# A change to a kernel

A Trainium2 kernel in raw Bass. Each change is traced through the code before it is run; then its result is given, and at the end why.

## The inputs

The reference program's inputs, by name, type and shape:

~~~text
L0_attn_x: float32 [16, 256, 128]
L0_attn_W: float32 [128, 384]
L0_attn_b: float32 [384]
L0_ffn_gamma_light: float32 [128]
L0_ffn_wq_light: float32 [128, 512]
L0_ffn_wkv_light: float32 [128, 1024]
L0_ffn_wo_light: float32 [512, 128]
L0_ffn_q_routing_token: float32 [128]
L0_ffn_kv_routing_token: float32 [128]
L0_ffn_gamma_heavy: float32 [128]
L0_ffn_wq_heavy: float32 [128, 512]
L0_ffn_wkv_heavy: float32 [1024, 128]
L0_ffn_wo_heavy: float32 [512, 128]
L0_c: float32 [16, 128]
L0_wmod: float32 [128, 768]
~~~

## The kernel

This version passes the check below. Parts that the changes do not touch are left out, as marked.

~~~python
from contextlib import ExitStack
import numpy as np
import concourse.bass as bass
from concourse import mybir
from concourse.alu_op_type import AluOpType as ALU
ACT = mybir.ActivationFunctionType
AX = mybir.AxisListType
F32 = mybir.dt.float32
F32R = mybir.dt.float32r
P = 128
B, N, D = 16, 256, 128
C = N // P
HEADS, DH = 8, 64
HID = HEADS * DH
# ... lines 15 to 21 left out
PAIRS = B // 2
def at_least(eng, sem, value):
    if isinstance(value, int) and value <= 0:
        return
    eng.wait_ge(sem, value)
def run_stages(eng, stages, units, first, last, extra=None):
    def step(p, k):
        for lag, f in stages:
            q, kk = p + (k - lag) // units, (k - lag) % units
            if isinstance(p, int) and not 0 <= q < PAIRS:
                continue
            f(q, kk)
        if extra is not None:
            extra(p, k)
    deepest = max(lag for lag, _ in stages)
    tail = -(-deepest // units)
    for p in range(first):
        for k in range(units):
            step(p, k)
    with eng.Fori(first, last) as p:
        for k in range(units):
            step(p, k)
    for p in range(last, PAIRS + tail):
        for k in range(units):
            step(p, k)
def adaln_routed_attention(nc, x, w_attn, b_attn, gamma_l, wq_l, wkv_l, wo_l, q_tok, kv_tok,
                           gamma_h, wq_h, wkv_h, wo_h, c, wmod, out):
    with ExitStack() as ctx:
# ... lines 50 to 53 left out
        ps = [ctx.enter_context(nc.psum_tensor(f"bank{i}", [P, 512], F32)) for i in range(8)]
# ... lines 55 to 81 left out
        VH_w = [sb(f"VH_w_{s}", [P, HID], F32R) for s in ("hi", "lo")]
# ... lines 83 to 85 left out
        R = 2 * B
# ... lines 87 to 101 left out
        selT = sb("selT", [P, 2, C, R])
# ... lines 103 to 161 left out
        xt = [[sb(f"xt{i}{s}", [P, N], F32R) for s in ("hi", "lo")] for i in two]
        xh = [sb(f"xh{i}", [P, C, D]) for i in two]
        U = [[sb(f"U{i}{s}", [P, HEADS, N], F32R) for s in ("hi", "lo")] for i in two]
        V = [sb(f"V{i}", [P, C, HID]) for i in two]
# ... lines 166 to 189 left out
        a = {n: sem("a_" + n) for n in (
            "xl", "hp", "hT", "qkp", "vp", "qkT", "v", "Sp", "sm", "nmx", "p", "PTp", "PT", "Op", "ri",
            "ao", "x1", "st", "mv", "ve", "rs", "nm", "hn", "hm", "h2", "ss", "ssc", "rn", "s4", "S", "xh",
            "xhd0", "xhd1", "xp", "xhi", "xlo")}
        r = {n: sem("r_" + n) for n in (
            "Sd", "Sp", "rows", "smax", "m", "t", "e", "ln", "na", "tf", "sc", "top", "left", "w1", "w", "selp",
            "selT", "cum", "pp", "pos")}
        lt = {n: sem("l_" + n) for n in (
            "xt0", "xt1", "up", "vp", "hi", "lo", "v", "Sp", "mx", "p", "ri", "pn", "PTp", "PT", "Op", "oT", "outp", "fin", "x")}
        hv = {n: sem("h_" + n) for n in (
            "xt0", "xt1", "G", "xqp", "xq", "gtp", "gt", "tp", "thi", "tlo", "vp", "v", "Sp", "mx", "p", "ri", "pn",
            "PTp", "PT", "Op", "oT", "outp", "rt", "scp", "fin", "ob", "out0", "out1")}
        block = ctx.enter_context(nc.Block())
        CD_FIRST = 8 * (PAIRS - 1) - CD_ITERS
        TOP_FIRST = CD_FIRST + CD_ITERS + 2
        def b_par(k):
            return k // 4
# ... lines 207 to 213 left out
        def _(sp):
# ... lines 215 to 228 left out
            with sp.Fori(0, PAIRS) as p:
# ... lines 230 to 234 left out
            def load_light(p, k):
                b = 2 * p + k
                at_least(sp, lt["Sp"], 4 * (b - 1))
                sp.dma_start(xt[k][0][:, :].bitcast(F32), XT_hi[:, b, :].bitcast(F32)).then_inc(lt[f"xt{k}"], 16)
                sp.dma_start(xt[k][1][:, :].bitcast(F32), XT_lo[:, b, :].bitcast(F32)).then_inc(lt[f"xt{k}"], 16)
            for k in range(2):
                load_light(0, k)
            with sp.Fori(1, PAIRS) as p:
# ... lines 243 to 245 left out
            for k in range(2):
                sp.wait_ge(a[f"xhd{k}"], 16 * PAIRS)
            def load_heavy(p, k):
                b = 2 * p + k
                at_least(sp, hv["vp"], 2 * (b - 1))
                at_least(sp, hv["xqp"], b - 1)
                sp.dma_start(xt[k][0][:, :].bitcast(F32), XT_hi[:, b, :].bitcast(F32)).then_inc(hv[f"xt{k}"], 16)
                sp.dma_start(xt[k][1][:, :].bitcast(F32), XT_lo[:, b, :].bitcast(F32)).then_inc(hv[f"xt{k}"], 16)
                sp.dma_start(xh[k][:, :, :].rearrange("p c d -> p (c d)"), xh_dram[b]).then_inc(hv[f"xt{k}"], 16)
# ... lines 255 to 261 left out
            with sp.Fori(2, PAIRS) as p:
# ... lines 263 to 265 left out
            for p in range(PAIRS - 2, PAIRS):
                for k in range(2):
                    store(p, k)
            for k in range(2):
                sp.wait_ge(hv[f"out{k}"], 16 * PAIRS)
        @block.gpsimd
        def _(pool):
# ... lines 273 to 288 left out
                               fill=MASKED, base=0, channel_multiplier=1).then_inc(g_tab, 1)
            pool.memset(log_k[0:B, :], float(np.log(np.float32(K_Q)))).then_inc(g_tab, 1)
            for n, (lo, hi) in enumerate(((0, 4 * C), (4 * C, B * C))):
                pool.wait_ge(ve1_done, n + 1)
                pool.tensor_tensor(rs1[:, lo:hi], ve1[:, lo:hi], neg_half[:, lo:hi], ALU.pow).then_inc(rs1_done, 1)
            def residual(p, k):
                b = 2 * p + k
                pool.wait_ge(a["ao"], 2 * b + 2)
                pool.tensor_tensor(X[:, b], X[:, b], ao[k][:, :, :], ALU.add).then_inc(a["x1"], 1)
            def ln2_rstd(p, k):
                pool.wait_ge(a["ve"], 2 * p + k + 1)
                at_least(pool, a["hn"], 2 * (2 * p + k - 1))
                pool.tensor_tensor(rs2[k][:, :], ve2[k][:, :], neg_half[:, 0:C], ALU.pow).then_inc(a["rs"], 1)
            def modulate(p, k):
                b = 2 * p + k
                pool.wait_ge(a["hn"], 2 * b + 2)
                if isinstance(b, int) and b == 0:
                    pool.wait_ge(mod_in, 16)
                pool.tensor_tensor(hm[k][:, :, :], hn[k][:, :, :],
                                   mod_bc[:, b, 1:2, :].broadcast_to([P, C, D]), ALU.mult).then_inc(a["hm"], 1)
                pool.wait_ge(a["hm"], b + 1)
                at_least(pool, a["ss"], 2 * (b - 1))
                at_least(pool, a["xh"], 2 * (b - 1))
                pool.tensor_tensor(h2[k][:, :, :], hm[k][:, :, :],
                                   mod_bc[:, b, 2:3, :].broadcast_to([P, C, D]), ALU.add).then_inc(a["h2"], 1)
            def rms(p, k):
                pool.wait_ge(a["ssc"], 2 * p + k + 1)
                at_least(pool, a["xh"], 2 * (2 * p + k - 1))
                pool.tensor_tensor(rn[k][:, :], ssc[k][:, :], neg_half[:, 0:C], ALU.pow).then_inc(a["rn"], 1)
            run_stages(pool, [(4, residual), (5, modulate), (4, ln2_rstd), (6, rms)], 2, 5, PAIRS)
            pool.wait_ge(a["xlo"], B)
            def normalise(p, k):
                g = 8 * p + k
                pool.wait_ge(lt["ri"], g + 1)
                q = pr[k % 4][:, :].rearrange("p (h t) -> p h t", h=4)
                pool.tensor_tensor(q, q, rinv[k % 4][:, :, None].broadcast_to([P, 4, P]), ALU.mult)\
                    .then_inc(lt["pn"], 1)
            def add_light(p, k):
                if k % 2 == 0:
                    return
                b, w = 2 * p + k // 4, k % 4 // 2
                pool.wait_ge(lt["fin"], 2 * b + w + 1)
                pool.tensor_tensor(X[:, b, w, :], X[:, b, w, :], tmp[w][:, 0, :], ALU.add).then_inc(lt["x"], 1)
            run_stages(pool, [(5, normalise), (9, add_light)], 8, 3, PAIRS)
            def normalise_h(p, k):
                g = 8 * p + k
                pool.wait_ge(hv["ri"], g + 1)
                q = pr[k % 4][:, :].rearrange("p (h t) -> p h t", h=2)
                pool.tensor_tensor(q, q, rinv[k % 4][:, 0:2, None].broadcast_to([P, 2, N]), ALU.mult)\
                    .then_inc(hv["pn"], 1)
            def add_heavy(p, k):
                if k % 4 != 3:
                    return
                b = 2 * p + k // 4
                pool.wait_ge(hv["fin"], 2 * b + 2)
# ... lines 344 to 350 stand in the diff
            act.dma_start(c_sb[:, :], c).then_inc(c_in, 16)
            act.dma_start(wmod_sb[:, :], wmod).then_inc(wmod_in, 16)
            act.dma_start(w_at[:, :], w_attn).then_inc(w_at_in, 16)
            act.dma_start(gam_col[:, 0:1], gamma_l.rearrange("(p a) -> p a", a=1)).then_inc(col_in, 16)
            act.dma_start(gam_col[:, 1:2], gamma_h.rearrange("(p a) -> p a", a=1)).then_inc(col_in, 16)
            act.dma_start(wq_raw[:, 0, :], wq_l).then_inc(wl_in, 16)
            act.dma_start(wkv_raw[:, :], wkv_l).then_inc(wl_in, 16)
            act.dma_start(wq_raw[:, 1, :], wq_h).then_inc(wh_in, 16)
            kv_rows = wkv_h.rearrange("(q i t m) d -> i t m q d", i=2, t=2, m=DH)
            for i in range(2):
                act.dma_start(wk_hT[i * DH:(i + 1) * DH, :, :], kv_rows[i, 0]).then_inc(wh_in, 16)
                act.dma_start(wv_hT[i * DH:(i + 1) * DH, :, :], kv_rows[i, 1]).then_inc(wh_in, 16)
            act.dma_start(wo_l_sb[:, :, :], wo_l.rearrange("(q p) d -> p q d", p=P)).then_inc(wo_in, 16)
            act.dma_start(wo_h_sb[:, :, :], wo_h.rearrange("(q p) d -> p q d", p=P)).then_inc(wo_in, 16)
            act.wait_ge(c_in, 16)
            act.activation(c_e[:, :], c_sb[:, :], ACT.Exp, scale=-1.0).then_inc(c_exp, 1)
            act.wait_ge(w_small, 2)
            act.wait_ge(col_sb, 2)
            rs1_bc = rs1[:, :].rearrange("p (b c) -> p b c", c=C)
            nm1_bc = nm1[:, :].rearrange("p (b c) -> p b c", c=C)
            def ln1(p, k):
                b = 2 * p + k
                if isinstance(b, int):
                    act.wait_ge(nm1_done, 1 if b < 4 else 2)
                at_least(act, a["hp"], b - 1)
                for i in range(C):
                    act.activation(xl[k][:, i, :], X[:, b, i, :], ACT.Identity, bias=nm1_bc[:, b, i:i + 1],
                                   scale=rs1_bc[:, b, i:i + 1]).then_inc(a["xl"], 1)
            def h_evac(p, k):
                b = 2 * p + k
                act.wait_ge(a["hp"], b + 1)
                at_least(act, a["vp"], b - 1)
                act.activation(hT[k][:, :], ps[0][:, 0:N], ACT.Identity, bias=modT[:, 0, bass.ds(b, 1)],
                               scale=modT[:, 1, bass.ds(b, 1)]).then_inc(a["hT"], 1)
            def ln2(p, k):
                b = 2 * p + k
                act.wait_ge(a["nm"], b + 1)
                at_least(act, a["hm"], b - 1)
                for i in range(C):
                    act.activation(hn[k][:, i, :], X[:, b, i, :], ACT.Identity, bias=nm2[k][:, i:i + 1],
                                   scale=rs2[k][:, i:i + 1]).then_inc(a["hn"], 1)
            def w_evac(p, k):
                n = 2 * p + k - 1
                if isinstance(n, int) and n in TRANSPOSED:
                    act.wait_ge(w_ps, n + 1)
                    dst = (wqT[:, 0], wkT[:, :, :], wqT[:, 1])[TRANSPOSED.index(n)]
                    act.activation(dst, ps[7][:, :].rearrange("p (q d) -> p q d", q=4), ACT.Copy).then_inc(w_tr, 1)
            def qk_evac(p, k):
                b = 2 * p + k
                act.wait_ge(a["qkp"], b + 1)
                at_least(act, a["Sp"], b - 1)
                act.activation(qT[k][:, :], ps[2][:, 0:N], ACT.Identity, bias=bq_sc[:, :], scale=ATTN_SCALE)\
                    .then_inc(a["qkT"], 1)
                act.activation(kT[k][:, :], ps[2][:, N:2 * N], ACT.Identity, bias=b_col[:, 1:2]).then_inc(a["qkT"], 1)
            def exps_a(p, k):
# ... lines 406 to 413 left out
            def pt_evac_a(p, k):
                b = 2 * p + k
                act.wait_ge(a["PTp"], b + 1)
                at_least(act, a["Op"], b - 1)
# ... lines 418 to 430 left out
            run_stages(act, [(2, qk_evac), (1, h_evac), (6, squares), (3, exps_a), (5, ln2), (0, ln1), (3, pt_evac_a),
                             (7, xt_hi)], 2, 5, PAIRS, extra=w_evac)
# ... lines 433 to 439 left out
            def u_hi(p, k):
                b, j = 2 * p + k // 4, k % 4
                act.wait_ge(lt["up"], 4 * b + j + 1)
                act.activation(U[b_par(k)][0][:, 2 * j:2 * j + 2, :], ps[j == 1][:, :].rearrange("p (h t) -> p h t", h=2),
                               ACT.Copy).then_inc(lt["hi"], 1)
            def v_evac_l(p, k):
# ... lines 446 to 448 left out
                act.wait_ge(lt["vp"], 2 * b + w + 1)
                at_least(act, lt["Op"], 4 * (b - 2) + 2 * (w + 1))
                act.activation(V[b_par(k)][:, w, :], ps[1][:, :], ACT.Copy).then_inc(lt["v"], 1)
            def o_evac(p, k):
                g, b, j = 8 * p + k, 2 * p + k // 4, k % 4
                w, half = j // 2, j % 2
                act.wait_ge(lt["Op"], g + 1)
                at_least(act, lt["outp"], 2 * b + w - 1)
                act.activation(oT[w][:, 2 * half:2 * half + 2, :],
                               ps[6][:, 0:2 * P].rearrange("p (q t) -> p q t", q=2), ACT.Copy).then_inc(lt["oT"], 1)
            def exps(p, k):
                g = 8 * p + k
                act.wait_ge(lt["mx"], g + 1)
                at_least(act, lt["PTp"], g - 3)
                for i in range(4):
                    act.activation(pr[k % 4][:, i * P:(i + 1) * P], ps[2 + k % 2][:, i * P:(i + 1) * P], ACT.Exp,
                                   bias=nmx[k % 4][:, i:i + 1],
                                   accum_out=sums[k % 4][:, i:i + 1]).then_inc(lt["p"], 1)
            def cd_act(p, k):
                u = 8 * p + k
                if not isinstance(p, int) or CD_FIRST <= u < CD_FIRST + CD_ITERS:
                    cd_sums(u - CD_FIRST)
                elif u == CD_FIRST + CD_ITERS + 1:
                    act.wait_ge(r["tf"], 1)
                    act.activation(score[:, :], cd_t[:, :], ACT.Exp).then_inc(r["sc"], 1)
            run_stages(act, [(7, o_evac), (1, v_evac_l), (0, u_hi), (0, cd_act), (3, exps)], 8, 3, PAIRS - 1)
            def xq_evac(p, k):
                if k % 4:
                    return
                b = 2 * p + k // 4
                act.wait_ge(hv["xqp"], b + 1)
                act.activation(xq[b_par(k)][:, :], ps[7][:, 0:NQ], ACT.Copy).then_inc(hv["xq"], 1)
            def gt_evac(p, k):
                if k % 4:
                    return
                b = 2 * p + k // 4
                act.wait_ge(hv["gtp"], b + 1)
                act.activation(GT[b_par(k)][:, :, :], ps[7][:, P:3 * P].rearrange("p (c t) -> p c t", c=C),
                               ACT.Copy).then_inc(hv["gt"], 1)
            def t_hi(p, k):
                g, j = 8 * p + k, k % 4
                act.wait_ge(hv["tp"], g + 1)
                act.activation(U[b_par(k)][0][:, 2 * j:2 * j + 2, 0:NQ],
                               ps[0][:, 0:2 * NQ].rearrange("p (h t) -> p h t", h=2), ACT.Copy).then_inc(hv["thi"], 1)
            def exps_h(p, k):
                g = 8 * p + k
                act.wait_ge(hv["mx"], g + 1)
                at_least(act, hv["PTp"], g - 3)
                for i in range(2):
                    act.activation(pr[k % 4][:, i * N:(i + 1) * N], ps[2 + k % 2][:, i * N:(i + 1) * N], ACT.Exp,
                                   bias=nmx[k % 4][:, i:i + 1],
                                   accum_out=sums[k % 4][:, i:i + 1]).then_inc(hv["p"], 1)
            def rt_evac(p, k):
                if k % 4 != 3:
                    return
                b = 2 * p + k // 4
                act.wait_ge(hv["outp"], b + 1)
                act.activation(rt[b_par(k)][:, :], ps[7][:, 0:D], ACT.Copy).then_inc(hv["rt"], 1)
            def pt_evac_h(p, k):
                g = 8 * p + k
                act.wait_ge(hv["PTp"], g + 1)
                at_least(act, hv["Op"], g - 1)
# ... lines 511 to 517 stand in the diff
            def triple(out, weights, moving, start=True, stop=True):
                pe.matmul(out, weights[1], moving[0], start=start, stop=False)
                pe.matmul(out, weights[0], moving[1], start=False, stop=False)
                return pe.matmul(out, weights[0], moving[0], start=False, stop=stop)
            pe.wait_ge(g_tab, 1)
            pe.wait_ge(c_act, 1)
            pe.transpose(ps[4][:, 0:B], c_s[:, :], ident[0:B, 0:B]).then_inc(cT_ps, 1)
            pe.wait_ge(cT_sb, 1)
            pe.wait_ge(wmod_in, 16)
            for j in range(2):
                mm = pe.matmul(ps[7][:, j * B:(j + 1) * B], wmod_sb[:, j * D:(j + 1) * D], cT[:, :],
                               start=True, stop=True)
            mm.then_inc(col_ps, 1)
            pe.matmul(ps[5][0:B, :], cT[:, :], wmod_sb[:, 2 * D:6 * D], start=True, stop=True).then_inc(row_ps, 1)
            pe.wait_ge(w_at_in, 16)
            def w_piece(p, k):
                n = 2 * p + k
                if not isinstance(n, int) or n >= len(W_PIECES):
                    return
                if n == 0:
                    pe.wait_ge(col_sb, 2)
                    pe.wait_ge(wl_in, 32)
                else:
                    pe.wait_ge(*evacuated(n - 1))
                if n == 4:
                    pe.wait_ge(wh_in, 80)
                what, light = W_PIECES[n].split()[0], "light" in W_PIECES[n]
                for q in range(4):
                    o = ps[7][:, q * P:(q + 1) * P]
                    if what == "wv":
                        mm = pe.transpose(o, wv_hT[:, q, :], ident[:, :])
                    elif what in ("wq", "wk"):
                        src = wkv_raw[:, 0:HID] if what == "wk" else wq_raw[:, 0 if light else 1, :]
                        mm = pe.transpose(o, src[:, q * P:(q + 1) * P], ident[:, :])
                    else:
                        r0 = DH * (what == "odd")
                        if light:
                            mm = pe.matmul(o, wkT[r0:r0 + DH, q, :], wqT[r0:r0 + DH, 0, q, :], start=True, stop=True)
                        else:
                            mm = pe.matmul(o, wqT[r0:r0 + DH, 1, q, :], wk_hT[r0:r0 + DH, q, :], start=True, stop=True)
                mm.then_inc(w_ps, 1)
            def h_transpose(p, k):
                b = 2 * p + k
                pe.wait_ge(a["xl"], 2 * b + 2)
                at_least(pe, a["hT"], b)
                for i in range(C):
                    mm = pe.transpose(ps[0][:, i * P:(i + 1) * P], xl[k][:, i, :], ident[:, :])
                mm.then_inc(a["hp"], 1)
            def query_key(p, k):
                b = 2 * p + k
                pe.wait_ge(a["hT"], b + 1)
                at_least(pe, a["qkT"], 2 * b)
                pe.matmul(ps[2][:, 0:N], w_at[:, 0:D], hT[k][:, :], start=True, stop=True)
                pe.matmul(ps[2][:, N:2 * N], w_at[:, D:2 * D], hT[k][:, :], start=True, stop=True).then_inc(a["qkp"], 1)
            def value_a(p, k):
# ... lines 573 to 577 left out
                mm.then_inc(a["vp"], 1)
# ... lines 579 to 591 left out
            def values_a(p, k):
# ... lines 593 to 598 left out
                pe.matmul(ps[6][:, P:2 * P], pta[k][:, 2 * P:3 * P], va[k][:, 1, :], start=False, stop=True)\
                    .then_inc(a["Op"], 1)
# ... lines 601 to 607 left out
            run_stages(pe, [(0, h_transpose), (2, value_a), (3, values_a), (1, scores_a), (0, query_key), (6, x_transpose),
                            (2, p_transpose_a)], 2, 5, PAIRS, extra=w_piece)
# ... lines 610 to 618 left out
            def project(p, k):
# ... lines 620 to 624 left out
                for i in range(2):
                    mm = triple(ps[j == 1][:, i * N:(i + 1) * N], [u[:, 2 * j + i, :] for u in U_w],
                                (XT_hi[:, b, :], XT_lo[:, b, :]))
                mm.then_inc(lt["up"], 1)
            def project_v(p, k):
                b, w, par = 2 * p + k // 4, k % 4 - 2, b_par(k)
# ... lines 631 to 636 left out
                pe.wait_ge(lt[f"xt{par}"], 32 * (p + 1))
                triple(ps[1][:, :], [t[:, w * P:(w + 1) * P] for t in xt[par]],
                       [v[:, :] for v in V_w]).then_inc(lt["vp"], 1)
            def scores(p, k):
                g, b, j, par = 8 * p + k, 2 * p + k // 4, k % 4, b_par(k)
# ... lines 642 to 644 left out
                triple(ps[2 + k % 2][:, :].rearrange("p (h t) -> p h t", h=4),
                       [t[:, w * P:(w + 1) * P] for t in xt[par]],
                       [u[:, 4 * half:4 * half + 4, w * P:(w + 1) * P] for u in U[par]]).then_inc(lt["Sp"], 1)
# ... lines 648 to 654 left out
            def values(p, k):
                g, b, j, par = 8 * p + k, 2 * p + k // 4, k % 4, b_par(k)
# ... lines 657 to 660 left out
                for q in range(2):
                    for i in range(2):
                        h = 4 * half + 2 * q + i
                        mm = pe.matmul(ps[6][i * DH:(i + 1) * DH, q * P:(q + 1) * P],
                                       V[par][:, w, h * DH:(h + 1) * DH],
                                       pt[k % 2][:, (2 * q + i) * P:(2 * q + i + 1) * P], start=True, stop=True)
                mm.then_inc(lt["Op"], 1)
            def out_light(p, k):
                if k % 2 == 0:
                    return
                g, b, w = 8 * p + k, 2 * p + k // 4, k % 4 // 2
                pe.wait_ge(lt["oT"], g + 1)
                at_least(pe, lt["fin"], 2 * b + w)
                for q in range(4):
                    mm = pe.matmul(ps[7][:, 0:D], oT[w][:, q, :], wo_l_sb[:, q, :], start=(q == 0), stop=(q == 3))
                mm.then_inc(lt["outp"], 1)
            run_stages(pe, [(3, scores), (0, project), (8, out_light), (5, p_transpose), (6, values), (0, project_v)],
                       8, 3, PAIRS - 1)
            pe.wait_ge(r["w"], 2)
            pe.wait_ge(lt["fin"], 2 * B)
            for n in range(2):
                for i in range(C):
                    mm = pe.transpose(ps[7][:, (n * C + i) * R:(n * C + i + 1) * R], wsel[:, n, i * P:(i + 1) * P],
                                      ident[0:R, 0:R])
            mm.then_inc(r["selp"], 1)
            pe.wait_ge(r["selT"], 1)
            pe.matmul(ps[7][:, 0:B], tri[:, :], selT[:, 1, 0, 0:B], start=True, stop=True)
            pe.matmul(ps[7][:, B:2 * B], tri[:, :], selT[:, 1, 1, 0:B], start=True, stop=False)
            pe.matmul(ps[7][:, B:2 * B], ones[:, :], selT[:, 1, 0, 0:B], start=False, stop=True).then_inc(r["cum"], 1)
            pe.wait_ge(r["pp"], 1)
            pe.wait_ge(lt["lo"], 4 * B)
            pe.wait_ge(lt["v"], 2 * B)
            pe.wait_ge(lt["p"], 32 * PAIRS)
            pe.wait_ge(lt["PT"], 8 * PAIRS)
            pe.wait_ge(lt["oT"], 8 * PAIRS)
            def gather(p, k):
                if k % 4:
                    return
                b, par = 2 * p + k // 4, b_par(k)
                pe.wait_ge(hv["G"], 2 * b + 2)
                pe.wait_ge(hv[f"xt{par}"], 48 * (p + 1))
                at_least(pe, hv["gt"], b - 1)
                for i in range(C):
                    mm = pe.matmul(ps[7][:, 0:NQ], xh[par][:, i, :], G[par][:, i, :], start=(i == 0), stop=(i == C - 1))
                mm.then_inc(hv["xqp"], 1)
            def g_transpose(p, k):
                if k % 4:
                    return
                b, par = 2 * p + k // 4, b_par(k)
                at_least(pe, hv["fin"], 2 * (b - 1))
                for i in range(C):
                    mm = pe.transpose(ps[7][:, P + i * P:P + (i + 1) * P], G[par][:, i, :], ident[:, :])
                mm.then_inc(hv["gtp"], 1)
            def project_h(p, k):
                g, b, j, par = 8 * p + k, 2 * p + k // 4, k % 4, b_par(k)
                pe.wait_ge(hv["xq"], b + 1)
                at_least(pe, hv["tlo"], g)
                for i in range(2):
# ... lines 719 to 729 stand in the diff
                at_least(pe, hv["p"], 2 * (g - 1))
                for i in range(2):
                    mm = triple(ps[2 + k % 2][:, i * N:(i + 1) * N], [u[:, 2 * j + i, 0:NQ] for u in U[par]],
                                (XT_hi[:, b, :], XT_lo[:, b, :]))
                mm.then_inc(hv["Sp"], 1)
            def p_transpose_h(p, k):
                g = 8 * p + k
                pe.wait_ge(hv["pn"], g + 1)
                at_least(pe, hv["PT"], g - 1)
                for i in range(4):
                    mm = pe.transpose(ps[4 + k % 2][:, i * P:(i + 1) * P], pr[k % 4][:, i * P:(i + 1) * P], ident[:, :])
                mm.then_inc(hv["PTp"], 1)
            def values_h(p, k):
                g, b, j, par = 8 * p + k, 2 * p + k // 4, k % 4, b_par(k)
                pe.wait_ge(hv["PT"], g + 1)
                pe.wait_ge(hv["v"], 2 * b + 2)
                at_least(pe, hv["oT"], g)
                for w in range(C):
                    for i in range(2):
                        h = 2 * j + i
                        mm = pe.matmul(ps[6][i * DH:(i + 1) * DH, 0:NQ], V[par][:, w, h * DH:(h + 1) * DH],
                                       pt[k % 2][:, (2 * i + w) * P:(2 * i + w + 1) * P],
                                       start=(w == 0), stop=(w == C - 1))
                mm.then_inc(hv["Op"], 1)
            def out_heavy(p, k):
                if k % 4 != 3:
                    return
                g, b, par = 8 * p + k, 2 * p + k // 4, b_par(k)
                pe.wait_ge(hv["oT"], g + 1)
                pe.wait_ge(hv["xq"], min(b + 4, B) if isinstance(b, int) else b + 4)
                if isinstance(b, int) and b + 4 > B:
                    pe.wait_ge(hv["gt"], min(b + 2, B))
                for q in range(4):
                    mm = pe.matmul(ps[7][:, 0:D], oT[par][:, q, :], wo_h_sb[:, q, :], start=(q == 0), stop=(q == 3))
                mm.then_inc(hv["outp"], 1)
            def scatter(p, k):
                if k % 4 != 3:
                    return
                b, par = 2 * p + k // 4, b_par(k)
                pe.wait_ge(hv["rt"], b + 1)
                for i in range(C):
# ... lines 771 to 778 stand in the diff
                (me, ce), (mo, co) = (st[..., 1], st[..., 2]), (st[..., 4], st[..., 5])
                dve.tensor_tensor(t[0], me, mo, ALU.add).then_inc(three, 1)
                dve.tensor_tensor(t[1], me, mo, ALU.subtract).then_inc(three, 1)
                dve.tensor_tensor(t[2], ce, co, ALU.add).then_inc(three, 1)
                dve.wait_ge(three, 3 * base + 3)
                dve.tensor_scalar(mean, t[0], 0.5, None, ALU.mult).then_inc(six, 1)
                dve.scalar_tensor_tensor(t[3], t[1], 0.25, t[1], ALU.mult, ALU.mult).then_inc(six, 1)
                dve.tensor_scalar(t[4], t[2], 1.0 / D, LN_EPS, ALU.mult, ALU.add).then_inc(six, 1)
                dve.wait_ge(six, 3 * base + 3)
                dve.tensor_tensor(ve, t[3], t[4], ALU.add).then_inc(seven, 1)
            def stats1(i):
                dve.wait_ge(x_in[i], 16)
                for b in range(4 * i, 4 * i + 4):
                    for q in range(C):
                        dve.bn_stats(st1[:, b, q, :], X[:, b, q, :]).then_inc(st1_done, 1)
            def mean_var1(n, lo, hi):
                dve.wait_ge(st1_done, C * hi)
                mean_var(st1[:, lo:hi, :, :].rearrange("p b c s -> p (b c) s"), [t1[:, i, C * lo:C * hi] for i in range(5)],
                         mean1[:, C * lo:C * hi], ve1[:, C * lo:C * hi], mv1_sums, mv1_parts, ve1_done, n)
            def neg_mean_rstd(n, lo, hi):
                dve.wait_ge(rs1_done, n + 1)
                dve.scalar_tensor_tensor(nm1[:, C * lo:C * hi], mean1[:, C * lo:C * hi], -1.0, rs1[:, C * lo:C * hi],
                                         ALU.mult, ALU.mult).then_inc(nm1_done, 1)
            dve.wait_ge(c_exp, 1)
            dve.tensor_scalar(c_d[:, :], c_e[:, :], 1.0, None, ALU.add).then_inc(c_den, 1)
            dve.wait_ge(c_den, 1)
            dve.reciprocal(c_r[:, :], c_d[:, :]).then_inc(c_den, 1)
            dve.wait_ge(c_den, 2)
            dve.wait_ge(c_in, 16)
            dve.tensor_tensor(c_s[:, :], c_sb[:, :], c_r[:, :], ALU.mult).then_inc(c_act, 1)
            stats1(0)
            mean_var1(0, 0, 4)
            dve.wait_ge(cT_ps, 1)
            dve.tensor_copy(cT[:, :], ps[4][:, 0:B]).then_inc(cT_sb, 1)
            dve.wait_ge(col_in, 64)
            dve.tensor_scalar(gam_sc[:, :], gam_col[:, :], HEAD_SCALE, None, ALU.mult).then_inc(w_small, 1)
            dve.tensor_scalar(bq_sc[:, :], b_col[:, 0:1], ATTN_SCALE, None, ALU.mult).then_inc(w_small, 1)
            stats1(1)
            neg_mean_rstd(0, 0, 4)
            dve.wait_ge(col_ps, 1)
            dve.tensor_copy(modT[:, 0, :], ps[7][:, 0:B]).then_inc(col_sb, 1)
            dve.tensor_scalar(modT[:, 1, :], ps[7][:, B:2 * B], 1.0, None, ALU.add).then_inc(col_sb, 1)
            dve.wait_ge(row_ps, 1)
            dve.tensor_copy(mod_raw[:, :, :], ps[5][0:B, :].rearrange("b (j d) -> b j d", j=4)).then_inc(row_sb, 1)
            stats1(2)
            dve.wait_ge(row_sb, 1)
            gates = mod_raw[:, 0:4:3, :]
            dve.tensor_scalar(gate_s[:, :, :], gates, 0.0, 2.0, ALU.is_ge, ALU.mult).then_inc(gate_done, 1)
            dve.scalar_tensor_tensor(gate_a[:, :, :], gates, -1.0, gates, ALU.mult, ALU.max).then_inc(gate_done, 1)
            dve.tensor_copy(mod_fix[:, 2, :], mod_raw[:, 1, :]).then_inc(fix_done, 1)
            dve.tensor_scalar(mod_fix[:, 1, :], mod_raw[:, 2, :], 1.0, None, ALU.add).then_inc(fix_done, 1)
            dve.wait_ge(gate_done, 2)
            dve.tensor_scalar(gate_m[:, :, :], gate_a[:, :, :], 0.25, None, ALU.max).then_inc(gate_done, 1)
            dve.wait_ge(gate_done, 3)
            dve.scalar_tensor_tensor(mod_fix[:, 0:4:3, :], gate_s[:, :, :], -1.0, gate_m[:, :, :], ALU.add, ALU.mult)\
# ... lines 834 to 837 left out
            dve.tensor_scalar(v_big[:, 0, :], wkv_raw[:, HID:2 * HID], gam_col[:, 0:1], None, ALU.mult).then_inc(v_scaled, 1)
# ... lines 839 to 847 left out
            def w_prods(p, k):
# ... lines 849 to 857 left out
                elif n == 8:
                    dve.wait_ge(w_prod, 5)
                    dve.tensor_copy(VH_w[0][:, :], v_big[:, 1, :]).then_inc(w_hi, 1)
                    dve.wait_ge(w_hi, 3)
                    dve.tensor_tensor(VH_w[1][:, :], v_big[:, 1, :], VH_w[0][:, :].bitcast(F32), ALU.subtract)\
                        .then_inc(w_split, 1)
                elif n not in TRANSPOSED:
                    dve.wait_ge(w_ps, n + 1)
                    if n == 7:
                        dve.tensor_scalar(v_big[:, 1, :], ps[7][:, :], gam_col[:, 1:2], None, ALU.mult).then_inc(w_prod, 1)
                    else:
                        dst, j = (big, 0) if n < 4 else (T_w, 1)
                        i = int("odd" in W_PIECES[n])
                        dve.scalar_tensor_tensor(dst[:, i:HEADS:2, :], ps[7][:, :].rearrange("p (h d) -> p h d", h=4),
                                                 gam_sc[:, j:j + 1], gam_bc[:, j:j + 1, :].broadcast_to([P, 4, D]),
                                                 ALU.mult, ALU.mult).then_inc(w_prod, 1)
            def v_evac(p, k):
                b = 2 * p + k
                dve.wait_ge(a["vp"], b + 1)
                at_least(dve, a["Op"], b - 1)
# ... lines 878 to 891 left out
            def neg_max_a(p, k):
# ... lines 893 to 895 left out
                dve.tensor_scalar(nmxa[k][:, :], mxa[k][:, :], -1.0, None, ALU.mult).then_inc(a["nmx"], 1)
            def attn_out(p, k):
                b = 2 * p + k
                dve.wait_ge(a["ri"], b + 1)
                dve.wait_ge(a["Op"], b + 1)
# ... lines 901 to 903 left out
                for i in range(C):
                    dve.scalar_tensor_tensor(ao[k][:, i, :], ps[6][:, i * P:(i + 1) * P], rinva[k][:, i:i + 1],
                                             mod_bc[:, b, 0, :], ALU.mult, ALU.mult).then_inc(a["ao"], 1)
# ... lines 907 to 919 left out
            def neg_mean_rstd2(p, k):
# ... lines 921 to 923 left out
                dve.scalar_tensor_tensor(nm2[k][:, :], mv2[k][:, :, 0], -1.0, rs2[k][:, :], ALU.mult, ALU.mult)\
                    .then_inc(a["nm"], 1)
            def route(p, k):
                b = 2 * p + k
                dve.wait_ge(a["h2"], b + 1)
                for i in range(C):
                    for t in range(2):
                        dve.tensor_tensor_reduce(rprod[:, k, 2 * i + t, :], h2[k][:, i, :], tok_bc[:, t, :], 1.0, 0.0,
                                                 ALU.mult, ALU.add, s4[k][:, 2 * i + t:2 * i + t + 1])\
# ... lines 933 to 939 left out
                dve.tensor_copy(S_all[:, b, :, :], s4[k][:, :].rearrange("p (c t) -> p c t", c=C)).then_inc(a["S"], 1)
            def xhat(p, k):
# ... lines 942 to 945 left out
                for i in range(C):
                    dve.tensor_scalar(xhs[k][:, i, :], h2[k][:, i, :], rn[k][:, i:i + 1], float(D) ** 0.5,
                                      ALU.mult, ALU.mult).then_inc(a["xh"], 1)
# ... lines 949 to 953 left out
            run_stages(dve, [(2, scores_ready), (4, stats_ready), (3, recip), (2, mask_max), (4, aggregate), (4, var_eps),
                             (2, neg_max_a), (5, route), (3, attn_out), (4, neg_mean_rstd2), (5, keep_scores), (6, xhat),
                             (7, xt_lo), (2, v_evac), (3, ln2_stats)], 2, 5, PAIRS, extra=w_prods)
# ... lines 957 to 975 left out
            def u_lo(p, k):
                b, j, par = 2 * p + k // 4, k % 4, b_par(k)
                dve.wait_ge(lt["hi"], 4 * b + j + 1)
                dve.tensor_tensor(U[par][1][:, 2 * j:2 * j + 2, :], ps[j == 1][:, :].rearrange("p (h t) -> p h t", h=2),
                                  U[par][0][:, 2 * j:2 * j + 2, :].bitcast(F32), ALU.subtract).then_inc(lt["lo"], 1)
# ... lines 981 to 989 left out
            def pt_evac(p, k):
                g = 8 * p + k
                dve.wait_ge(lt["PTp"], g + 1)
                at_least(dve, lt["Op"], g - 1)
                dve.tensor_copy(pt[k % 2][:, :], ps[4 + k % 2][:, :]).then_inc(lt["PT"], 1)
            def finish_light(p, k):
                if k % 2 == 0:
                    return
                b, w = 2 * p + k // 4, k % 4 // 2
                dve.wait_ge(lt["outp"], 2 * b + w + 1)
                at_least(dve, lt["x"], 2 * b + w - 1)
                dve.tensor_tensor(tmp[w][:, 0, :], ps[7][:, 0:D], mod_bc[:, b, 3, :], ALU.mult).then_inc(lt["fin"], 1)
            def top_round(n):
                src = score if n == 0 else left[(n + 1) % 2]
                if n:
                    dve.wait_ge(r["left"], n)
                dve.max(top8[n % 2][:, :], src[:, :]).then_inc(r["top"], 1)
                dve.wait_ge(r["top"], n + 1)
                dve.match_replace(left[n % 2][:, :], top8[n % 2][:, :], src[:, :], -1.0).then_inc(r["left"], 1)
            def cd_dve(p, k):
                u = 8 * p + k
                if not isinstance(p, int) or CD_FIRST < u < CD_FIRST + CD_ITERS:
                    cd_next(u - CD_FIRST)
                elif u == CD_FIRST + CD_ITERS:
                    dve.wait_ge(r["ln"], CD_ITERS)
                    dve.tensor_scalar(cd_na[:, :], cd_ln[:, :], cd_m[:, :], log_k[:, :], ALU.add, ALU.subtract)\
                        .then_inc(r["na"], 1)
                    dve.wait_ge(r["na"], CD_ITERS)
                    dve.tensor_scalar(cd_t[:, :], s_rows[:, :], cd_na[:, :], 0.0, ALU.subtract, ALU.min).then_inc(r["tf"], 1)
                elif TOP_FIRST <= u < 8 * PAIRS:
                    if u == TOP_FIRST:
                        dve.wait_ge(r["sc"], 1)
                    for n in range(3 * (u - TOP_FIRST), min(3 * (u - TOP_FIRST + 1), NQ // 8)):
                        top_round(n)
                elif u == 8 * PAIRS:
                    dve.tensor_scalar(w1m[:, :], score[:, :], -1.0, 1.0, ALU.mult, ALU.add).then_inc(r["w1"], 1)
                    dve.wait_ge(r["w1"], 1)
                    dve.tensor_tensor(wsel[:, 0, :], score[:, :], w1m[:, :], ALU.add).then_inc(r["w"], 1)
                    dve.wait_ge(r["left"], NQ // 8)
                    dve.tensor_scalar(wsel[:, 1, :], left[(NQ // 8 - 1) % 2][:, :], -1.0, None, ALU.is_equal)\
                        .then_inc(r["w"], 1)
            run_stages(dve, [(5, recip), (9, finish_light), (1, u_lo), (6, pt_evac), (3, neg_max)], 8, 3, PAIRS - 1,
                       extra=cd_dve)
            dve.wait_ge(r["selp"], 1)
            dve.tensor_copy(selT[:, :, :, :].rearrange("p n c r -> p (n c r)"), ps[7][:, 0:2 * C * R]).then_inc(r["selT"], 1)
            dve.wait_ge(r["cum"], 1)
            dve.wait_ge(r["selT"], 1)
            dve.tensor_tensor(pos_p[:, :, :], ps[7][:, 0:C * B].rearrange("p (c b) -> p c b", c=C),
                              selT[:, 1, :, 0:B], ALU.mult).then_inc(r["pp"], 1)
            dve.wait_ge(r["pp"], 1)
            dve.tensor_scalar(pos[:, :, :], pos_p[:, :, :], -1.0, None, ALU.add).then_inc(r["pos"], 1)
            dve.wait_ge(r["pos"], 1)
            def one_hot(p, k):
                if k % 4:
                    return
                b, par = 2 * p + k // 4, b_par(k)
                at_least(dve, hv["gtp"], b - 1)
                for i in range(C):
                    dve.tensor_scalar(G[par][:, i, :], iota[:, :], pos[:, i, bass.ds(b, 1)], None, ALU.is_equal)\
                        .then_inc(hv["G"], 1)
            def t_lo(p, k):
                g, b, j, par = 8 * p + k, 2 * p + k // 4, k % 4, b_par(k)
                dve.wait_ge(hv["thi"], g + 1)
# ... lines 1053 to 1064 stand in the diff
                dve.tensor_reduce(nmx[k % 4][:, 0:2], ps[2 + k % 2][:, :].rearrange("p (h t) -> p h t", h=2), AX.X,
                                  ALU.max, negate=True).then_inc(hv["mx"], 1)
            def recip_h(p, k):
                g = 8 * p + k
                dve.wait_ge(hv["p"], 2 * g + 2)
                dve.reciprocal(rinv[k % 4][:, 0:2], sums[k % 4][:, 0:2]).then_inc(hv["ri"], 1)
            def o_evac_h(p, k):
                g, b, j, par = 8 * p + k, 2 * p + k // 4, k % 4, b_par(k)
                dve.wait_ge(hv["Op"], g + 1)
                at_least(dve, hv["outp"], b - 1)
                dve.tensor_copy(oT[par][:, j, :], ps[6][:, 0:NQ]).then_inc(hv["oT"], 1)
            def finish_heavy(p, k):
                if k % 4 != 3:
                    return
                b, par = 2 * p + k // 4, b_par(k)
                dve.wait_ge(hv["scp"], b + 1)
                at_least(dve, hv["ob"], b - 1)
                for i in range(C):
                    dve.scalar_tensor_tensor(tmp[par][:, i, :], ps[7][:, P + i * P:P + (i + 1) * P],
# ... lines 1084 to 1091 stand in the diff
def kernel(**inputs):
    import numpy as _np
    import concourse.bacc as _bacc
    from concourse import mybir as _mybir
    from concourse.bass_utils import run_bass_kernel_spmd as _run
    nc = _bacc.Bacc("TRN2", target_bir_lowering=False, num_devices=1)
    arrays, args = {}, []
    for name in _INS:
        arr = _np.ascontiguousarray(inputs[name])
        arrays[f"in_{name}"] = arr
        args.append(nc.dram_tensor(f"in_{name}", arr.shape, _mybir.dt.from_np(arr.dtype), kind="ExternalInput").ap())
    out = nc.dram_tensor("out", (B, N, D), F32, kind="ExternalOutput").ap()
    adaln_routed_attention(nc, *args, out)
    r = _run(nc, [arrays], core_ids=[0])
    return r.results[0]["out"]
~~~

## The check

Each version is built for the chip and then run in the instruction-level simulator with its race detector on. The run must end, and the outputs must be finite and agree with the reference within bounds. A version can fail by a data race, a semaphore race, a deadlock, NaN or inf, wrong values, a read of memory that it has not written, or a refusal by the build. The simulator fills memory that was never written with NaN and refuses most reads of bytes that still belong to an earlier tile.

## Change 1, to the kernel above

~~~diff
--- before.py
+++ after.py
@@ -344,7 +344,7 @@
                 at_least(pool, hv[f"out{b_par(k)}"], 16 * p)
                 pool.tensor_tensor(ob[b_par(k)][:, :, :], X[:, b], tmp[b_par(k)][:, :, :], ALU.add)\
                     .then_inc(hv["ob"], 1)
-            run_stages(pool, [(6, normalise_h), (11, add_heavy)], 8, 3, PAIRS)
+            run_stages(pool, [(3, normalise_h), (11, add_heavy)], 8, 3, PAIRS)
         @block.scalar
         def _(act):
             act.preload_act_table_set("natural_log_exp_and_others")
@@ -511,7 +511,7 @@
                 act.activation(pt[k % 2][:, :], ps[4 + k % 2][:, :], ACT.Copy).then_inc(hv["PT"], 1)
             act.wait_ge(lt["Op"], 8 * PAIRS)
             act.wait_ge(lt["PT"], 8 * PAIRS)
-            run_stages(act, [(8, pt_evac_h), (5, exps_h), (2, t_hi), (10, rt_evac), (7, gt_evac), (0, xq_evac)],
+            run_stages(act, [(0, xq_evac), (10, rt_evac), (5, pt_evac_h), (0, t_hi), (7, gt_evac), (2, exps_h)],
                        8, 3, PAIRS)
         @block.tensor
         def _(pe):
@@ -719,11 +719,13 @@
                     mm = pe.matmul(ps[0][:, i * NQ:(i + 1) * NQ], T_w[:, 2 * j + i, :], xq[par][:, :],
                                    start=True, stop=True)
                 mm.then_inc(hv["tp"], 1)
-                if j % 2:
-                    w = j // 2
-                    at_least(pe, hv["v"], 2 * b + w)
-                    triple(ps[1][:, :], [t[:, w * P:(w + 1) * P] for t in xt[par]],
-                           [v[:, :] for v in VH_w]).then_inc(hv["vp"], 1)
+            def project_vh(p, k):
+                b, w, par = 2 * p + k // 4, k % 4 // 2, b_par(k)
+                if k % 2 == 0:
+                    return
+                at_least(pe, hv["v"], 2 * b + w)
+                triple(ps[1][:, :], [t[:, w * P:(w + 1) * P] for t in xt[par]],
+                       [v[:, :] for v in VH_w]).then_inc(hv["vp"], 1)
             def scores_h(p, k):
                 g, b, j, par = 8 * p + k, 2 * p + k // 4, k % 4, b_par(k)
                 pe.wait_ge(hv["tlo"], g + 1)
@@ -771,8 +773,8 @@
                     mm = pe.matmul(ps[7][:, P + i * P:P + (i + 1) * P], GT[par][:, i, :], rt[par][:, :],
                                    start=True, stop=True)
                 mm.then_inc(hv["scp"], 1)
-            run_stages(pe, [(4, scores_h), (2, project_h), (8, values_h), (10, out_heavy), (11, scatter),
-                            (7, g_transpose), (7, p_transpose_h), (0, gather)], 8, 3, PAIRS)
+            run_stages(pe, [(6, values_h), (0, gather), (0, project_vh), (7, g_transpose), (4, p_transpose_h),
+                            (0, project_h), (9, out_heavy), (10, scatter), (1, scores_h)], 8, 3, PAIRS)
         @block.vector
         def _(dve):
             def mean_var(st, t, mean, ve, three, six, seven, base=0):
@@ -1053,12 +1055,14 @@
                 dve.tensor_tensor(U[par][1][:, 2 * j:2 * j + 2, 0:NQ],
                                   ps[0][:, 0:2 * NQ].rearrange("p (h t) -> p h t", h=2),
                                   U[par][0][:, 2 * j:2 * j + 2, 0:NQ].bitcast(F32), ALU.subtract).then_inc(hv["tlo"], 1)
-                if j % 2:
-                    w = j // 2
-                    dve.wait_ge(hv["vp"], 2 * b + w + 1)
-                    at_least(dve, hv["Op"], 4 * (b - 1))
-                    dve.tensor_scalar(V[par][:, w, :], ps[1][:, :], selT[:, 0, w, bass.ds(B + b, 1)], None, ALU.mult)\
-                        .then_inc(hv["v"], 1)
+            def v_evac_h(p, k):
+                b, w, par = 2 * p + k // 4, k % 4 // 2, b_par(k)
+                if k % 2 == 0:
+                    return
+                dve.wait_ge(hv["vp"], 2 * b + w + 1)
+                at_least(dve, hv["Op"], 4 * (b - 1))
+                dve.tensor_scalar(V[par][:, w, :], ps[1][:, :], selT[:, 0, w, bass.ds(B + b, 1)], None, ALU.mult)\
+                    .then_inc(hv["v"], 1)
             def neg_max_h(p, k):
                 g = 8 * p + k
                 dve.wait_ge(hv["Sp"], g + 1)
@@ -1084,8 +1088,8 @@
                                              selT[:, 0, i, bass.ds(b, 1)], mod_bc[:, b, 3, :], ALU.mult, ALU.mult)\
                         .then_inc(hv["fin"], 1)
             dve.wait_ge(lt["x"], 2 * B)
-            run_stages(dve, [(0, one_hot), (3, t_lo), (6, recip_h), (4, neg_max_h), (8, o_evac_h), (11, finish_heavy)],
-                       8, 3, PAIRS)
+            run_stages(dve, [(7, o_evac_h), (12, finish_heavy), (1, v_evac_h), (0, one_hot), (1, t_lo), (2, neg_max_h),
+                             (3, recip_h)], 8, 3, PAIRS)
 _INS = ["L0_attn_x", "L0_attn_W", "L0_attn_b", "L0_ffn_gamma_light", "L0_ffn_wq_light", "L0_ffn_wkv_light",
         "L0_ffn_wo_light", "L0_ffn_q_routing_token", "L0_ffn_kv_routing_token", "L0_ffn_gamma_heavy",
         "L0_ffn_wq_heavy", "L0_ffn_wkv_heavy", "L0_ffn_wo_heavy", "L0_c", "L0_wmod"]
~~~

### Trace

**Step 1, the hunks.**
- Pool: `normalise_h` moves from lag 6 to 3; `add_heavy` stays at 11. It touches `pr`, `rinv`, `pn`, `fin`, `ob`.
- Scalar: order and lags become xq_evac 0, rt_evac 10, pt_evac_h 5, t_hi 0, gt_evac 7, exps_h 2. It touches banks 0, 2 to 5, 7.
- PE: the value projection leaves `project_h` and becomes `project_vh` (bank 1, `vp`, `v`).
- PE list: values_h 6, gather 0, project_vh 0, g_transpose 7, p_transpose_h 4, project_h 0, out_heavy 9, scatter 10, scores_h 1.
- Vector: `v_evac_h` is split out of `t_lo`, with the same waits and operands.
- Vector list: o_evac_h 7, finish_heavy 12, v_evac_h 1, one_hot 0, t_lo 1, neg_max_h 2, recip_h 3.

**Step 2, the loops.** At step n = 8p + k a stage of lag L handles unit n − L. Units run 0 to 63. For p from 3 to 7 the smallest q is 3 + (0 − 12)//8 = 1, so no dynamic index is negative. The tail is 2 pairs, steps 64 to 79. Vector finishes unit 63 at step 75, so every unit is served.

**Step 3, can the engines block each other?** First trips: one_hot(0) feeds gather(0), then xq_evac(0), project_h(0), t_hi(0), all at step 0. At step 1 PE runs project_vh(1), then project_h(1) waits `tlo` ≥ 1, which Vector's t_lo(0) at step 1 supplies. Before it in step 1 Vector has v_evac_h(0), which returns on even k, and one_hot(1), which returns because its k is not a multiple of 4.

General step n on PE:
- values_h(n−6) needs `PT` from Scalar step n−1 and `oT` ≥ n−6 from o_evac_h(n−7), first on Vector's step n, which needs `Op` from PE step n−1.
- p_transpose_h(n−4) needs Pool step n−1, which needs recip_h(n−4) on Vector step n−1, which needs exps_h(n−4) on Scalar step n−2.
- project_h(n) and scores_h(n−1) need t_lo(n−1) on Vector step n, behind v_evac_h(n−1), whose `vp` comes from PE step n−1.
- out_heavy(n−9) needs `oT` from Vector step n−2; scatter(n−10) needs rt_evac(n−10) on Scalar step n, which needs PE step n−1.

Pool's add_heavy(n−11) at step n needs finish_heavy(n−11) at Vector step n+1. That needs Vector's step n, whose neg_max_h needs PE step n−1 and so Pool step n−2. It needs also o_evac_h(n−6), from values_h at the head of PE step n, resting on Pool step n−3. Nothing leads back to Pool step n. No cycle appears.

**Step 4, reused buffers.**
- Bank 1: project_vh waits `at_least(pe, hv["v"], 2 * b + w)`. Its `xt` reads follow the gather of the same b, which waited `48 * (p + 1)`.
- `V`: v_evac_h waits `Op` ≥ 4(b−1), which covers values_h of b−2. The first write is covered by `dve.wait_ge(lt["x"], 2 * B)`.
- Bank 0: project_h waits `tlo` ≥ g. Bank 6: values_h waits `oT` ≥ g. Banks 2 and 3: scores_h waits `p` ≥ 2(g−1).
- `pr`, `sums`, `rinv`: exps_h(g) waits `PTp` ≥ g−3, so transpose g−4 and its normalise are done, and recip_h(g) follows exps_h(g).
- `pt`: pt_evac_h waits `Op` ≥ g−1. Banks 4 and 5: p_transpose_h waits `PT` ≥ g−1.
- `oT[par]`: o_evac_h waits `outp` ≥ b−1. `GT`: g_transpose's `fin` ≥ 2(b−1) covers scatter(b−2).

**Step 5, bank 7.** It holds gather's columns 0:NQ, the transposes and scatter at P:3P, and out_heavy's 0:D. PE order around step 4m is gather(m), out_heavy(m−3), scatter(m−3) at 4m+1, g_transpose(m−1) at 4m+3, gather(m+1).

Middle trip, m = 8: out_heavy(5) waits `xq` ≥ 9, so gather(8) is evacuated. scatter(5) waits `rt` ≥ 6. g_transpose(7) waits `fin` ≥ 12, so finish_heavy(5) has read scatter(5). gather(9) waits `gt` ≥ 8. Each use is separated.

**Step 6, the last batches.** Does something still separate finish_heavy from the next bank 7 write once gathers and transposes run out?
- b = 13, step 64: g_transpose(14) at step 63 waited `fin` ≥ 26, and out_heavy waits `gt` ≥ 15. Closed.
- b = 14, step 68: g_transpose(15) at step 67 waited `fin` ≥ 28, covering batch 13, and out_heavy waits `gt` ≥ 16. Closed.
- b = 15, step 72: scatter(14) ran at step 69, and no g_transpose(16) exists. out_heavy(15) waits `oT` ≥ 64, `xq` ≥ 16 and `gt` ≥ min(17, 16) = 16. None of these names `fin` of batch 14.

**Step 7, can `oT` ≥ 64 carry that order?** Before the change, o_evac_h(63) with lag 8 ran at Vector step 71, and finish_heavy(14), unit 59 with lag 11, at step 70. The finish came first on Vector's in-order queue, so `oT` = 64 implied it.

Now o_evac_h(63) with lag 7 runs at step 70, and finish_heavy(14) with lag 12 at step 71. So `oT` can reach 64 before finish_heavy(14) has read bank 7, and PE may start out_heavy(15), writing `ps[7][:, 0:D]`, while Vector reads `ps[7][:, P + i * P:P + (i + 1) * P]`. The Trainium skill states that a PE write and a Vector read of one bank and quadrant at once raise PSUM_COLLISION, even at disjoint columns.

**Step 8, is another path available?** scatter(15) at step 73 waits only `rt` ≥ 16, from rt_evac(15), which waits `outp` ≥ 16 from out_heavy(15). Scalar has no wait on `fin`; PE steps 70 and 71 have no live units. Thus scatter(15) rewrites P:3P, the very bytes finish_heavy(14) reads, and no semaphore orders the two. finish_heavy(14) itself also waits `ob` ≥ 13 from Pool, which can delay its reads further. Both functions' bodies are fully printed around these waits.

**Step 9, forecast.** No deadlock, illegal operand or unwritten read was found. The fault is the missing order at the last batch: finish_heavy(14) against out_heavy(15) and scatter(15) in bank 7. It follows from program order on every schedule, so a race detector should report it even where Vector happens to finish early; wrong values would only be a possible later effect. A data race is forecast.

Verdict before the run: it fails with a data race (chance of passing: 6 in 100).

### Result

The version failed with a data race.

~~~text
PsumBankConflict: PSUM bank conflict (core 0): DVE READ(bank7) and the earlier PE WRITE(bank7) both use PSUM bank 7, partitions 0-31, and nothing orders them: the earlier instruction is PE instruction #2891 and engine DVE is only synchronized with PE instructions through #2887.
Prior Instruction I-5452 :  PE Matmult out=[dt.float32@bank7_set:[[512, 128], [1, 128]]] in=[dt.float32@wo_h_sb_set+384:[[512, 128], [1, 128]], dt.float32@oT1_set+384:[[512, 128], [1, 128]]] start_tensor_calc=False stop_tensor_calc=True tile_size=(128, 128) tile_position=(0, 0)  update:S[h_outp]++1
Current Instruction I-7605 : DVE TensorScalarPtr wait:S[h_ob]>=13 out=[dt.float32@tmp0_set:[[256, 128], [1, 128]]] in=[dt.float32@bank7_set+128:[[512, 128], [1, 128]], dt.float32@selT_set+14:[[128, 128], [1, 1]], dt.float32@mod_bc_set+7552:[[8192, 128], [1, 128]]] op0=AluOpType.mult reverse0=False op1=AluOpType.mult reverse1=False apply_transpose=False is_tensor_scalar_addr=False is_scalar_tensor_tensor=True is_tensor_tensor_scan=False negate_second_output=False  update:S[h_fin]++1
~~~

## Trying a fix

Step 7 found this fault. The PE write I-5452, `h_outp` with `oT1`, is out_heavy(15); the DVE read I-7605, waiting `h_ob` >= 13 at `selT` offset 14, is finish_heavy(14). PE must wait for `fin` >= 30, which also covers scatter(15) of step 8.

~~~diff
--- before.py
+++ after.py
@@ -762,4 +762,5 @@
                 if isinstance(b, int) and b + 4 > B:
                     pe.wait_ge(hv["gt"], min(b + 2, B))
+                    pe.wait_ge(hv["fin"], 2 * b)
                 for q in range(4):
                     mm = pe.matmul(ps[7][:, 0:D], oT[par][:, q, :], wo_h_sb[:, q, :], start=(q == 0), stop=(q == 3))
~~~

For b = 15 the wait asks for 30 increments, those of batches 0 to 14, so both reads of finish_heavy(14) precede the write. No cycle: finish_heavy(14) needs scatter(14), PE step 69, and out_heavy(15) stands at step 72. For b = 13 and 14 the counts 26 and 28 were already implied. Earlier bank 7 uses keep their waits. A second fault hidden behind this one is the remaining risk, and looks small. Chance of passing: 92 in 100.

The patched version passed the check.

The pass confirms, in the simulator only since the patched version was not run on a chip, that the added wait orders bank 7 and brings no deadlock. It cures the fault and keeps every line of the change. Only the wait of b = 15 adds order, giving up just the unsafe overlap of `out_heavy(15)` with `finish_heavy(14)`. Exchanging the new lags of `o_evac_h` and `finish_heavy` for 8 and 11 is another likely place, untested, which takes back part of the change.

## Why change 1 failed

The deciding rule is the Trainium skill's, in its page on PSUM: a PE write and a Vector read of one bank and quadrant at once collide, even at disjoint columns. Before the change, Vector's in-order queue put the finish ahead of the evacuation whose `oT` count PE awaited. A chip would be exposed: error 1004, and wrong data likely if the two overlap. Not run on a chip.

The trace in hindsight. Step 7 decided it, by recounting the two Vector stages and so removing `oT` ≥ 64 as the order; step 6 had isolated batch 15. The message confirms that pair and bank 7. Step 8's second pair, `scatter(15)` against `finish_heavy(14)`, is the same missing order; the message does not name it, and the patched version removes it, since its new `fin` wait stands ahead of `scatter(15)` on PE. The pass of the patched version also bears out, for the simulator, that steps 3 and 4 missed no deadlock or unsafe buffer reuse.

To carry over. When stage lags or their order change in a software pipeline, recheck every reuse of a PSUM bank or a buffer that was ordered only by another stage's place on the same engine queue. Check the last batches separately, because waits from later batches no longer exist there.
